# A change to a kernel

A Trainium2 kernel in raw Bass. Each change is traced through the code before it is run; then its result is given, and at the end why.

## The inputs

The reference program's inputs, by name, type and shape:

~~~text
x: float32 [6250, 256]
src: int32 [106250]
dst: int32 [106250]
L0_gnn_W1: float32 [256, 64]
L0_gnn_b1: float32 [64]
L0_gnn_W2: float32 [64, 1024]
L0_gnn_b2: float32 [1024]
L0_ffn_gate_w: float32 [256, 16]
L0_ffn_gate_b: float32 [16]
L0_ffn_w1: float32 [16, 256, 512]
L0_ffn_b1: float32 [16, 512]
L0_ffn_w2: float32 [16, 512, 256]
L0_ffn_b2: float32 [16, 256]
L0_ffn_gamma: float32 [256]
L0_ffn_beta: float32 [256]
~~~

## The kernel

This version passes the check below. Parts that the changes do not touch are left out, as marked.

~~~python
import concourse.bass as bass
from concourse import mybir
from contextlib import ExitStack
P = 128
N, C = 6250, 256
EDGES = 106250
HID = 64
E, F = 16, 512
NT = -(-N // P)
LAST = N - (NT - 1) * P
EPS = 1e-5
EC = EDGES // P
ETAIL = EDGES - EC * P
GC = 32
NCH = 832
# ... lines 16 to 25 left out
GT = 7
# ... lines 27 to 31 left out
NDG = len(DG)
# ... lines 33 to 46 left out
CAP = 6400
MT = (2 * N + E * (P - 1)) // P
XROWS = E * CAP
WCOLS = 2 * C * F // P
W2COLS = C * F // P
W1BUFS = 4
XW = C + 5
XBUFS, OBUFS, HBUFS = 4, 11, 14
SOON, SOON_G, SOLO = 13, 3, 2
XNBUFS = 3
X_AT = E * WCOLS * 4 - 2 * GT * C * 4
TRASH = 2 * NT * P
assert MT <= P and N + P <= CAP
assert sum(n for _, n in DG[:SOON_G + 1]) * 2 * P - E * (P - 1) >= SOON * P and SOON <= E and SOON_G < NDG - 1
assert all((n * DIV_MUL) >> DIV_SHIFT == n // LOD for n in range(PAD_DST + 1)) and HD * LOD == NT * P >= N
assert NG * GC == NCH and NG % 2 == 0 and NGT * GT == NT and sum(n for _, n in DG) == sum(n for _, n in FG) == NT
def build(nc, x, src, dst, gW1, gb1, gW2, gb2, gate_w, gate_b, w1, b1, w2, b2, gamma, beta, out):
    fp32, bf16, fp16 = mybir.dt.float32, mybir.dt.bfloat16, mybir.dt.float16
    i32, u32 = mybir.dt.int32, mybir.dt.uint32
    ALU = mybir.AluOpType
    ACT = mybir.ActivationFunctionType
    AX = mybir.AxisListType
    ds = bass.ds
    ctx = ExitStack()
    with ctx:
        def sb(name, shape, dt):
            return ctx.enter_context(nc.sbuf_tensor(name, shape, dt))
        def sem(name):
            return ctx.enter_context(nc.semaphore(name))
        key_rows = nc.dram_tensor("key_rows", (3, NCH, P), fp16, kind="Internal").ap()
        dis_lin = nc.dram_tensor("dis_lin", (NT * P,), fp32, kind="Internal").ap()
        xs = nc.dram_tensor("xs", (XROWS + P, XW), fp32, kind="Internal").ap()
        ys = nc.dram_tensor("ys", (TRASH + MT * P, C), fp32, kind="Internal").ap()
        W = sb("W", [P, E * WCOLS], fp32)
        XH = sb("XH", [P, NT, C], fp32)
        RB = 14336
        R = sb("R", [P, RB // 4], fp32)
        def carve(base, start):
            at = [start]
            def take(dims, dt):
                size = {fp32: 4, i32: 4, u32: 4, bf16: 2, fp16: 2}[dt]
                n = size
                for d in dims:
                    n *= d
                n = -(-n // 4) * 4
                v = base[:, at[0] // 4:(at[0] + n) // 4]
                if dt != fp32:
                    v = v.bitcast(dt)
                at[0] += n
                if len(dims) == 2:
                    v = v.rearrange("p (a b) -> p a b", a=dims[0])
                elif len(dims) == 3:
                    v = v.rearrange("p (a b c) -> p a b c", a=dims[0], b=dims[1])
                elif len(dims) == 4:
                    v = v.rearrange("p (a b c d) -> p a b c d", a=dims[0], b=dims[1], c=dims[2])
                return v
            return take, at
        EARLY = 4
        EARLY_W2 = EARLY * WCOLS // W2COLS
        take, at = carve(W, EARLY * WCOLS * 4)
# ... lines 107 to 130 left out
        take, at = carve(W, ints)
# ... lines 132 to 137 left out
        take, at = carve(R, 0)
# ... lines 139 to 151 left out
        D_AT = E * W2COLS * 4 + W1BUFS * 2 * F * 4
        take, at = carve(W, D_AT)
# ... lines 154 to 158 left out
        take, at = carve(W, X_AT)
        x_in = take([2, GT, C], fp32)
        take, at = carve(W, X_AT)
        W1S = [take([2, F], fp32) for _ in range(W1BUFS - 1)] + [bra0.rearrange("p a b c -> p (a b c)").rearrange("p (k f) -> p k f", k=2)]
        gamma_bc = take([C], fp32)
        beta_bc = take([C], fp32)
        assert at[0] <= E * WCOLS * 4
        take, at = carve(W, X_AT)
        gW2_rows = take([4 * C], fp32)
        take, at = carve(R, 0)
        zrows = take([XW], fp32)
# ... lines 170 to 172 left out
        assert at[0] <= RB
        take, at = carve(R, XW * 4)
        X3 = take([XBUFS, XW], fp32)
        XT3 = take([2, 2, P], fp32)
        HT3 = take([2, 4, P], fp32)
        ratio = take([XBUFS], fp32)
        denom = take([XBUFS], fp32)
        share = take([XBUFS], fp32)
        first = take([XBUFS], fp32)
        weight = take([XBUFS], fp32)
        home = take([HBUFS], i32)
        O_more = [take([C], fp32) for _ in range(2)]
        assert at[0] <= RB
# ... lines 186 to 191 stand in the diff
        take, at = carve(W, 0)
        y_two = [take([FT, 2, C], fp32) for _ in range(YBUFS)]
# ... lines 194 to 201 left out
        assert at[0] <= X_AT
        ident = sb("ident", [P, P], fp32)
        identb = sb("identb", [P, P], bf16)
        upper = sb("upper", [P, P], bf16)
        onesb = sb("onesb", [P, P], bf16)
        zerob = sb("zerob", [P, P], bf16)
        iota_p = sb("iota_p", [P, 1], fp32)
# ... lines 209 to 215 left out
        take, at = carve(gW2_all, 0)
        Z1 = take([2, C], fp32)
        Z3 = take([2, C], fp32)
        assert at[0] <= 4 * C * 4
        take, at = carve(gW2_all, 0)
        fin_k = take([SOON, E], fp32)
        posk = take([SOON], fp32)
        assert at[0] <= 4 * C * 4
# ... lines 224 to 227 left out
        b1T = sb("b1T", [P, E, 4], fp32)
# ... lines 229 to 233 left out
        assert len(O3) == OBUFS
        ones1 = sb("ones1", [P, 1], fp32)
# ... lines 236 to 241 stand in the diff
        wts = sb("wts", [P, NT], fp32)
        vcol = sb("vcol", [P, 2], fp32)
        th = sb("th", [HID, 1], fp32)
        mv2 = sb("mv2", [P, GT, 2], fp32)
        st2 = sb("st2", [P, GT, 6], fp32)
        logit = sb("logit", [P, GT, E], fp32)
        top = sb("top", [P, GT, 8], fp32)
        topi = sb("topi", [P, GT, 8], u32)
        SLOT = sb("SLOT", [P, NT, 2], fp32)
        oh = sb("oh", [P, 2, GT, E], fp32)
        cnt_in = sb("cnt_in", [P, GT + 1, E], bf16)
        posq = sb("posq", [P, GT, E], fp32)
        prodq = sb("prodq", [P, GT, E], fp32)
# ... lines 255 to 272 stand in the diff
        taken = sb("taken", [P, E], fp32)
        steps16 = sb("steps16", [P, E], fp32)
        PS = ctx.enter_context(nc.psum_tensor("PS", [P, 8, 512], fp32))
        def wt2(e_col, j):
            return W[:, ds(e_col + j * C, C)]
        def load_expert(eng, e, done):
            eng.dma_start(W[:, e * W2COLS:(e + 1) * W2COLS].rearrange("p (j h) -> p j h", j=4),
                          w2[e].rearrange("(j p) h -> p j h", j=4)).then_inc(done, 16)
        weights_in = sem("weights_in")
        def linker(eng, signal, start=0):
            state = [start, 0]
            def link(ins):
                state[1] += 1
                ins.then_inc(signal, 1)
                eng.wait_ge(signal, state[0] + state[1])
            def rebase(base):
                state[0], state[1] = base, 0
# ... lines 290 to 292 left out
        def wait_past(eng, signal, count):
            if not isinstance(count, int) or count > 0:
                eng.wait_ge(signal, count)
# ... lines 296 to 353 left out
        z_ready = sem("z_ready")
        sig_ready = sem("sig_ready")
# ... lines 356 to 362 stand in the diff
        turned1 = sem("turned1")
        affined = sem("affined")
# ... lines 365 to 372 left out
        xn_sent = [sem(f"xn_sent{b}") for b in range(XNBUFS)]
# ... lines 374 to 377 left out
        masked2 = sem("masked2")
        counted = sem("counted")
# ... lines 380 to 385 stand in the diff
        tab_ready = sem("tab_ready")
        tab_turned = sem("tab_turned")
        tables_out = sem("tables_out")
        soon_out = sem("soon_out")
        def x_loads(g):
# ... lines 391 to 405 stand in the diff
        mm2_done = sem("mm2_done")
        ratio_ready = sem("ratio_ready")
        denom_ready = sem("denom_ready")
        share_ready = sem("share_ready")
        first_ready = sem("first_ready")
# ... lines 411 to 414 left out
        o_ready = sem("o_ready")
        o_sent = [sem(f"o_sent{b}") for b in range(OBUFS)]
        beta_added = sem("beta_added")
        y_in = [sem(f"y_in{b}") for b in range(YBUFS)]
        y_summed = sem("y_summed")
        def y_sum(g, j):
            return PS[:, 4 * (g % 2) + j // 2, (j % 2) * C:(j % 2 + 1) * C]
        def y_loads(g):
            return 16 * (g // YBUFS + 1) + (16 if g == NFG - 1 else 0)
        def stores(g):
# ... lines 425 to 433 left out
        def wait_out(eng, g):
            if g in FADD:
                eng.wait_ge(out_added[FADD.index(g)], 16)
            else:
                eng.wait_ge(out_sent[g % SBUFS], stores(g))
# ... lines 439 to 441 left out
        with nc.Block() as block:
            @block.gpsimd
            def _(pool):
# ... lines 445 to 448 left out
                pool.iota(iota2, pattern=[[1, P], [0, 2]], base=0, channel_multiplier=0,
                          allow_small_or_imprecise_dtypes=True).then_inc(iotas_set, 1)
                made = [0]
                def const(ins):
                    ins.then_inc(consts_set, 1)
                    made[0] += 1
                const(pool.memset(ident[:, :], 0.0))
                const(pool.memset(identb[:, :], 0.0))
                const(pool.memset(zerob[:, :], 0.0))
                pool.wait_ge(consts_set, made[0])
                for m in (identb, ident):
                    const(pool.affine_select(out=m[:, :], in_=m[:, :], compare_op=ALU.not_equal, fill=1.0,
                                             base=0, pattern=[[-1, P]], channel_multiplier=1))
                const(pool.memset(upper[:, :], 1.0))
                const(pool.memset(onesb[:, :], 1.0))
# ... lines 464 to 477 stand in the diff
                                         base=0, pattern=[[1, P]], channel_multiplier=-1))
                const(pool.affine_select(out=rowmask[:, :], in_=rowmask[:, :], compare_op=ALU.is_gt, fill=0.0,
                                         base=LAST, pattern=[[0, 1]], channel_multiplier=-1))
                assert made[0] == N_CONSTS
                link = linker(pool, pool_step)
                pool.iota(colA, pattern=[[1, KA], [0, KB]], base=0, channel_multiplier=0,
                          allow_small_or_imprecise_dtypes=True).then_inc(pool_step, 1)
                pool.iota(colB, pattern=[[0, KA], [1, KB]], base=0, channel_multiplier=0,
                          allow_small_or_imprecise_dtypes=True).then_inc(pool_step, 1)
                pool.iota(colJ, pattern=[[1, NT]], base=0, channel_multiplier=0,
                          allow_small_or_imprecise_dtypes=True).then_inc(pool_step, 1)
                link.state[1] += 3
                link(pool.iota(iota_p[:, :], pattern=[[0, 1]], base=0, channel_multiplier=1,
                               allow_small_or_imprecise_dtypes=True))
                link(nc.gpsimd.tensor_scalar(mA, iota_p[:, :], LOD - 0.5, -4.0, ALU.is_gt, ALU.mult))
                link(nc.gpsimd.tensor_scalar(mB, iota_p[:, :], LOD + KA - 0.5, -4.0, ALU.is_gt, ALU.mult))
                link(nc.gpsimd.tensor_scalar(keyp[:, :], mA, LOD / 4.0, iota_p[:, :], ALU.mult, ALU.add))
                link(nc.gpsimd.tensor_scalar(keyp[:, :], mB, KA / 4.0, keyp[:, :], ALU.mult, ALU.add))
                link(nc.gpsimd.tensor_tensor(mA, mA, mB, ALU.subtract))
                link(nc.gpsimd.tensor_scalar(penA, colA, keyp[:, :], None, ALU.is_equal))
                link(nc.gpsimd.tensor_scalar(penB, colB, keyp[:, :], None, ALU.is_equal))
# ... lines 499 to 507 left out
                nc.gpsimd.tensor_scalar(sel[:, 0:1], iota_p[:, :], HD - 0.5, None, ALU.is_lt).then_inc(tables_set, 1)
                nc.gpsimd.tensor_scalar(sel[:, 1:2], iota_p[:, :], HD - 0.5, None, ALU.is_gt).then_inc(tables_set, 1)
                pool.wait_ge(acc_done, 1)
                nc.gpsimd.memset(zrows, 0.0).then_inc(zrows_set, 1)
                pool.wait_ge(zrows_set, 1)
                nc.gpsimd.memset(zrows[:, C + 2:C + 3], -1.0).then_inc(zrows_set, 1)
                pool.wait_ge(zrows_set, 2)
                nc.gpsimd.memset(zrows[:, C + 4:C + 5], 1.0e6).then_inc(zrows_set, 1)
                def scatter(g, j):
                    rows = LAST if DG[g][0] + j == NT - 1 else P
                    for k in range(2):
                        nc.gpsimd.indirect_dma_start(
                            out=xs[:, :], out_offset=bass.IndirectOffsetOnAxis(ap=slot_i[0:rows, g % XNBUFS, j, k:k + 1], axis=0),
                            in_=xn[0:rows, g % XNBUFS, j, :], in_offset=None).then_inc(xn_sent[g % XNBUFS], 16)
# ... lines 522 to 531 left out
                pool.wait_ge(slots_ready, NDG)
# ... lines 533 to 550 left out
            def _(sp):
# ... lines 552 to 574 left out
                def load_x(g):
                    t, n = DG[g]
                    full = n if g < NDG - 1 else n - 1
# ... lines 578 to 581 left out
                    if g == NDG - 1:
# ... lines 583 to 595 left out
                    load_expert(sp, e, weights_in)
                for g in range(2, NDG):
# ... lines 598 to 612 stand in the diff
                    sp.dma_start(W1S[t % W1BUFS].rearrange("p k f -> p (k f)"),
# ... lines 614 to 619 stand in the diff
                for t in range(MT):
# ... lines 621 to 627 stand in the diff
                        sp.wait_ge(kept_ready, t + 1)
                        sp.wait_ge(home_ready, t + 1)
                        if t + XBUFS == SOON:
                            for b in range(XNBUFS):
# ... lines 632 to 637 stand in the diff
                        sp.dma_start(out[t0 * P:(t0 + n) * P, :].rearrange("(t p) c -> p t c", p=P),
                                     XH[:, t0:t0 + n, :]).then_inc(base_stored, 16)
                sp.wait_ge(mm2_done, MT)
                for b in range(OBUFS):
                    sp.wait_ge(o_sent[b], 16 * ((MT - 1 - b) // OBUFS + 1))
# ... lines 643 to 672 left out
            def _(act):
# ... lines 674 to 681 left out
                act.activation(dhi, hi_i, ACT.Copy).then_inc(dst_split, 1)
                act.wait_ge(dst_ints, 2)
                act.activation(da, tmp_i, ACT.Copy).then_inc(dst_split, 1)
                act.wait_ge(dst_ints, 3)
                act.activation(db, hi_i, ACT.Copy).then_inc(dst_split, 1)
                for s in range(3):
                    act.wait_ge(rows_turned, s + 1)
                    turned = PS[:, B_ROWS + s, :].bitcast(bf16).rearrange("p (b m) -> p b m", m=P)
                    act.activation(rowsT[:, s, 0:BLK - 1, :], turned[:, 0:BLK - 1, :], ACT.Copy).then_inc(rows_copied, 1)
                    act.activation(rowsT[0:64, s, BLK - 1, :], turned[0:64, BLK - 1, :], ACT.Copy).then_inc(rows_copied, 1)
# ... lines 692 to 725 left out
                act.activation(sd[:, :], lnsq, ACT.Copy).then_inc(sq_done, 1)
                act.wait_ge(src_ints, 2)
                act.activation(slo, tmp_i, ACT.Copy).then_inc(src_split, 1)
                act.activation(shi, hi_i, ACT.Copy).then_inc(src_split, 1)
                act.wait_ge(gb2_in, 32)
                act.activation(gW2_sb[:, :].rearrange("h (k j p) -> h k j p", k=2, j=4),
                               gW2_rows[0:HID, :].rearrange("h (k p j) -> h k j p", k=2, j=4), ACT.Copy).then_inc(gW2_turned, 1)
# ... lines 733 to 744 left out
                act.activation(disT[0:HD, :], PS[0:HD, B_DIS, 0:LOD], ACT.Copy).then_inc(dis_copied, 1)
# ... lines 746 to 755 left out
                for n in range(NSLOT):
# ... lines 757 to 760 left out
                    act.activation(masked[0:2 * HD, n % 3, :].rearrange("p (h m) -> p h m", h=2),
                                   PS[0:2 * HD, bank:bank + 2, :], ACT.Relu).then_inc(masked_ready, 1)
# ... lines 763 to 765 left out
                    if n == NSLOT - 8:
                        act.wait_ge(dis_back, 1)
                        act.activation(dis[:, :], PS[:, B_DIS, LOD:LOD + NT], ACT.Copy).then_inc(dis_copied, 1)
# ... lines 769 to 777 left out
                act.activation(vrows[:, :], PS[:, 4, 0:C], ACT.Copy).then_inc(v_rows_copied, 1)
                act.wait_ge(v_turned, 1)
                act.activation(vcol[:, :], PS[:, 2, 0:2], ACT.Copy).then_inc(v_copied, 1)
# ... lines 781 to 800 left out
                def normalise(g):
                    t, n = DG[g]
                    act.wait_ge(norm2, g + 1)
                    if g >= XNBUFS:
                        act.wait_ge(xn_sent[g % XNBUFS], sends(g - XNBUFS))
                    act.activation(xn[:, g % XNBUFS, 0:n, C + 4], tokc[:, t:t + n], ACT.Copy)
                    def copy_turned(b):
# ... lines 808 to 811 left out
                        act.activation(xnT[:, 2 * b:2 * b + m], PS[:, 6, 0:m * C].rearrange("p (j k m) -> p j k m", j=m, k=2),
                                       ACT.Copy).then_inc(turned2_read, 1)
                    for j in range(n):
                        act.activation(xn[:, g % XNBUFS, j, 0:C], XH[:, t + j, :], ACT.Identity, bias=nmr[:, t + j:t + j + 1],
# ... lines 816 to 833 left out
                for g in range(2, NDG):
                    root2(g)
                    normalise(g)
# ... lines 837 to 852 stand in the diff
                                   ).then_inc(ratio_ready, 1)
                def relu(t, e):
                    u = t % 2
# ... lines 856 to 862 stand in the diff
                def keep(t):
                    b = t % XBUFS
                    act.wait_ge(first_ready, t + 1)
# ... lines 866 to 884 stand in the diff
                act.activation(warm[:, 1:2], ones1[:, :], ACT.Sqrt)
# ... lines 886 to 903 left out
            def _(pe):
# ... lines 905 to 912 left out
                pe.wait_ge(consts_set, N_CONSTS)
                pe.wait_ge(dst_split, 4)
                for s, values in enumerate((dlo, da, db)):
                    turned = PS[:, B_ROWS + s, :].bitcast(bf16).rearrange("p (b m) -> p b m", m=P)
                    for b in range(BLK):
                        cols = min(P, NCH - b * P)
# ... lines 919 to 928 left out
                nc.tensor.transpose(PS[0:LOD, B_G, 0:HD], degT[0:HD, :], ident[0:HD, 0:HD]).then_inc(deg_turned, 1)
                pe.wait_ge(dis_ready, 1)
                nc.tensor.transpose(PS[0:HD, B_DIS, 0:LOD], disA[0:LOD, :], ident[0:LOD, 0:LOD]).then_inc(dis_turned, 1)
                pe.wait_ge(table_ready, 1)
                pe.wait_ge(tables_set, N_TABLES)
                def rows_of(n):
# ... lines 935 to 939 left out
                    for h in range(2):
                        at = (8 * i + 4 * h) * P
# ... lines 942 to 944 left out
                def values_of(n):
# ... lines 946 to 949 left out
                    for c in range(8):
                        at = 2 * (8 * i + c)
# ... lines 952 to 966 left out
                for n in range(NSLOT):
# ... lines 968 to 972 left out
                    if n == NSLOT - 12:
                        pe.wait_ge(dis_in, 16)
                        pe.wait_ge(dis_copied, 1)
                        nc.tensor.transpose(PS[:, B_DIS, LOD:LOD + NT], disR[0:NT, :], ident[0:NT, 0:NT]).then_inc(dis_back, 1)
# ... lines 977 to 981 left out
                nc.tensor.transpose(PS[:, 7, 0:E * 4], b1_rows[:, :], ident[0:E * 4, 0:E * 4]).then_inc(b1_turned, 1)
# ... lines 983 to 1008 left out
                for k in range(2):
                    for j in range(4):
                        at = (4 * k + j) * P
# ... lines 1012 to 1060 left out
                def prefix(g):
                    t, n = DG[g]
                    pe.wait_ge(counted, g + 1)
                    pe.wait_ge(x_added, GCH[min(g + 1, NDG - 1)][-1] + 1)
# ... lines 1065 to 1095 left out
                for g in range(2, NDG):
                    if g + 2 < NDG:
                        turn1(GCH[g + 2][0])
                    if g + 1 < NDG:
                        back(GCH[g + 1][0])
                    turn2(g, 0)
                    if g + 2 < NDG:
# ... lines 1103 to 1109 left out
                    if g + 1 < NDG:
                        back(GCH[g + 1][1])
# ... lines 1112 to 1137 stand in the diff
                    if t >= 2:
                        pe.wait_ge(relu_act, t - 1)
                    if t >= 2 + SOLO:
                        pe.wait_ge(relu_dve, t - 1 - SOLO)
                    for j in range(4):
                        for k in range(2):
                            last = nc.tensor.matmul(PS[:, 2 + 2 * u + j // 2, (j % 2) * P:(j % 2 + 1) * P], W1S[b][:, k, j * P:(j + 1) * P],
                                                    XT3[:, u, k, :], start=(k == 0), stop=(k == 1))
                    last.then_inc(mm1_done, 1)
                def down(t, e):
                    u = t % 2
                    pe.wait_ge(relu_act, t + 1)
                    if t >= SOLO:
                        pe.wait_ge(relu_dve, t + 1 - SOLO)
                    if t >= 1:
                        pe.wait_ge(o_ready, t)
                    for j in range(4):
                        last = nc.tensor.matmul(PS[:, 6, 0:C], HT3[:, u, j, :], wt2(e * W2COLS, j),
                                                start=(j == 0), stop=(j == 3))
                    last.then_inc(mm2_done, 1)
# ... lines 1158 to 1174 stand in the diff
                        turn_tables()
                down(MT - 1, e_next)
                for g in range(NFG):
# ... lines 1178 to 1181 left out
                    for j in range(n):
                        for k in range(2):
                            last = nc.tensor.matmul(y_sum(g, j), ident[:, :], y_two[g % YBUFS][:, j, k, :],
# ... lines 1185 to 1187 left out
            def _(dve):
# ... lines 1189 to 1193 left out
                link(nc.vector.scalar_tensor_tensor(dlo, hi_i, -float(LOD), dst_i, ALU.mult, ALU.add))
# ... lines 1195 to 1226 left out
                def select(g):
# ... lines 1228 to 1230 left out
                    nc.vector.tensor_scalar(oh_t[0:KT, g % 2, :], keys[0:KT, g % 2, :], keyp[0:KT, :], None,
                                            ALU.is_equal).then_inc(oht_ready, 1)
# ... lines 1233 to 1248 left out
                for g in range(NG):
# ... lines 1250 to 1261 left out
                    for k in range(2):
                        ins = nc.vector.tensor_tensor(weighted[u][:, :, k * NT:(k + 1) * NT, :], oh_hi[u][:, :, 0:NT, :],
# ... lines 1264 to 1313 left out
                def route(g):
# ... lines 1315 to 1323 left out
                    if g >= XNBUFS:
                        dve.wait_ge(xn_sent[u], sends(g - XNBUFS))
# ... lines 1326 to 1339 left out
                    nc.vector.tensor_tensor(cnt_in[:, GT - n:GT, :], oh[:, 0, 0:n], oh[:, 1, 0:n], ALU.add).then_inc(counted, 1)
                def place(g):
# ... lines 1342 to 1346 left out
                    link(nc.vector.tensor_tensor(carry[:, :], AT[g][:, n * E:(n + 1) * E], carry[:, :], ALU.add))
                    dve.sem_inc(prefix_read, 1)
                    for k in range(2):
                        link(nc.vector.tensor_tensor(prodq[:, 0:n, :], oh[:, k, 0:n], posq[:, 0:n, :], ALU.mult))
                        link(nc.vector.tensor_reduce(SLOT[:, t:t + n, k:k + 1].rearrange("p t o -> p (t o)"),
                                                     prodq[:, 0:n, :], AX.X, ALU.add))
# ... lines 1353 to 1361 left out
                def fill_soon():
                    link(nc.vector.tensor_tensor(p16[:, :], carry[:, :], ecap[:, :], ALU.subtract))
                    link(nc.vector.tensor_copy(cnti[:, :], p16[:, :]))
# ... lines 1365 to 1367 left out
                    link(nc.vector.tensor_tensor(fin_k, full.unsqueeze(1).to_broadcast([P, SOON, E]),
                                                 iota16[:, 0:SOON].unsqueeze(2).to_broadcast([P, SOON, E]), ALU.is_le))
                    link(nc.vector.tensor_reduce(et_bc[:, 0:SOON], fin_k, AX.X, ALU.add))
                    dve.sem_inc(soon_out, 1)
# ... lines 1372 to 1378 stand in the diff
                    link(nc.vector.tensor_scalar(p16[:, :], full, float(SOON), None, ALU.min))
                    link(nc.vector.tensor_copy(taken[:, :], p16[:, :]))
                    link(nc.vector.tensor_tensor(taken[:, 1:E], p16[:, 1:E], p16[:, 0:E - 1], ALU.subtract))
                    link(nc.vector.tensor_scalar(steps16[:, :], taken[:, :], -1.0, None, ALU.mult))
                    link(nc.vector.tensor_tensor(steps16[:, 0:E - 1], taken[:, 1:E], taken[:, 0:E - 1], ALU.subtract))
                link(nc.vector.tensor_copy(carry[:, :], ecap[:, :]))
# ... lines 1385 to 1398 left out
                for g in range(2, NDG):
# ... lines 1400 to 1402 left out
                    if g + 1 < NDG:
# ... lines 1404 to 1406 left out
                    if g + 1 < NDG:
                        widest(GCH[g + 1][1])
                    place(g - 1)
                    if g - 1 == SOON_G:
                        fill_soon()
# ... lines 1412 to 1417 stand in the diff
                    link(nc.vector.tensor_copy(cnti[:, :], p16[:, :]))
# ... lines 1419 to 1426 stand in the diff
                def tables_c():
                    link(nc.vector.tensor_reduce(et[:, 0:1], fin16[:, :], AX.X, ALU.add))
                    link(nc.vector.tensor_tensor(nt16[:, :], nt16[:, :], steps16[:, :], ALU.subtract))
# ... lines 1430 to 1476 stand in the diff
                def share_of(t):
                    b = t % XBUFS
# ... lines 1479 to 1483 left out
                    nc.vector.tensor_scalar(weight[:, b:b + 1], first[:, b:b + 1], ratio[:, b:b + 1], share[:, b:b + 1],
                                            ALU.max, ALU.mult).then_inc(weight_ready, 1)
                def base_of(t, e):
                    b = t % XBUFS
# ... lines 1488 to 1491 left out
                    nc.vector.scalar_tensor_tensor(Z3[:, t % 2, :], b2_bc[:, ds(e, 1), :].rearrange("p o c -> p (o c)"),
                                                   weight[:, b:b + 1], Z1[:, t % 2, :], ALU.mult, ALU.add).then_inc(base_ready, 1)
                def weigh_out(t):
                    u, b, o = t % 2, t % XBUFS, t % OBUFS
# ... lines 1496 to 1498 left out
                        dve.wait_ge(o_sent[o], 16 * (t // OBUFS))
                    nc.vector.scalar_tensor_tensor(O3[o], PS[:, 6, 0:C], weight[:, b:b + 1], Z3[:, t % 2, :],
# ... lines 1501 to 1513 stand in the diff
                        if t >= 1:
                            home_of(t + 1)
# ... lines 1516 to 1528 left out
                weigh_out(MT - 1)
# ... lines 1530 to 1545 left out
                def times_gamma(g, lo, hi):
# ... lines 1547 to 1550 left out
                    ins = nc.vector.tensor_tensor(scaled[g % SBUFS][:, lo:hi], y_hat[g % 2][:, lo:hi],
# ... lines 1552 to 1591 left out
~~~

## The check

Each version is built for the chip and then run in the instruction-level simulator with its race detector on. The run must end, and the outputs must be finite and agree with the reference within bounds. A version can fail by a data race, a semaphore race, a deadlock, NaN or inf, wrong values, a read of memory that it has not written, or a refusal by the build. The simulator fills memory that was never written with NaN and refuses most reads of bytes that still belong to an earlier tile. The race detector takes semaphore waits and drains, with what follows from them, as order. Queue order serves between TensorE's matmuls and transposes, except in the row-tile case below; on another engine it does not order a compute instruction's write after an earlier compute instruction's read, whatever the distance. It also counts as data races, when nothing orders them, two engines on one PSUM bank and 32-partition quadrant, reads included; two matmuls from different row tiles of one tiling mode into one bank and quadrant; and two Pool instructions in which different Q7 cores both read or both write the same 16 partitions, the cores being counted from each operand's start partition. A wait on an engine's compute instruction covers its earlier compute instructions. Most reads of SBUF or PSUM bytes last written under another tensor's name are refused, padding included.

## Change 1, to the kernel above

~~~diff
--- before.py
+++ after.py
@@ -186,6 +186,10 @@
         take, at = carve(W, D_AT + 4 * XNBUFS * GT * XW)
         O3 = [take([C], fp32) for _ in range(OBUFS - 4)] + [O_last] + O_more
         assert at[0] <= D_AT + 4 * (XNBUFS * GT * XW + GT * 2 * P)
+        XB_U = (NDG - 3) % XNBUFS
+        take, at = carve(W, D_AT + 4 * XB_U * GT * XW)
+        XB3 = take([XBUFS, 4, C // 4], fp32)
+        assert at[0] <= D_AT + 4 * (XB_U + 1) * GT * XW
         take, at = carve(W, E * W2COLS * 4)
         b2_bc = take([E, C], fp32)
         assert at[0] <= D_AT
@@ -236,6 +240,7 @@
         sd = sb("sd", [P, NT], fp32)
         dis = sb("dis", [P, NT], fp32)
         tmpa = sb("tmpa", [P, NT], fp32)
+        tmpb = sb("tmpb", [P, NT], fp32)
         table = sb("table", [P, 2 * HD], fp16)
         sel = sb("sel", [P, 2], fp16)
         keyp = sb("keyp", [P, 1], fp32)
@@ -255,18 +260,16 @@
         carry = sb("carry", [P, E], fp32)
         ecap = sb("ecap", [P, E], fp32)
         slot_i = sb("slot_i", [P, XNBUFS, GT, 2], i32)
-        ends16 = sb("ends16", [P, E], fp32)
-        again = sb("again", [P, MT], fp32)
+        pad_i = sb("pad_i", [1, E], i32)
         cnti = sb("cnti", [P, E], i32)
         nt16 = sb("nt16", [P, E], fp32)
         cum = sb("cum", [P, 2, E], fp32)
         fin16 = sb("fin16", [P, E], fp32)
         p16 = sb("p16", [P, E], fp32)
-        et = sb("et", [P, 6], fp32)
+        et = sb("et", [P, 4], fp32)
         tokc = sb("tokc", [P, NT], fp32)
         trash = sb("trash", [P, MT], fp32)
         et_diag = sb("et_diag", [P, P], bf16)
-        again_diag = table[:, :].bitcast(bf16)
         et_bc = sb("et_bc", [P, P], fp32)
         tile_e = sb("tile_e", [1, P], i32)
         tile_r = sb("tile_r", [1, P], i32)
@@ -356,7 +359,7 @@
         coef_ready = sem("coef_ready")
         b1_turned = sem("b1_turned")
         B_DEG, B_ACC, B_G, B_ROWS, B_DIS, B_R = 0, 0, 1, 2, 3, 4
-        N_CONSTS = 17
+        N_CONSTS = 16
         N_TABLES = 3
         NSLOT = 4 * NG
         xin_in = [sem("xin_in0"), sem("xin_in1")]
@@ -380,6 +383,7 @@
         prefixed = sem("prefixed")
         prefix_read = sem("prefix_read")
         slots_ready = sem("slots_ready")
+        pads_ready = sem("pads_ready")
         pads_in = sem("pads_in")
         zrows_set = sem("zrows_set")
         rstd2 = sem("rstd2")
@@ -391,15 +395,18 @@
             return 16 * (g // 2 + 1) + (16 if g == NDG - 1 else 0)
         def sends(g):
             return 16 * 2 * sum(DG[h][1] for h in range(g % XNBUFS, g + 1, XNBUFS))
+        def pad_row(eng, e):
+            row = eng.value_load(pad_i[0:1, e:e + 1], min_val=0, max_val=XROWS - P)
+            eng.dma_start(xs[ds(row, P), :], zrows).then_inc(pads_in, 16)
         TA = [PS[:, 2 * u:2 * u + 2, :].rearrange("p b c -> p (b c)").rearrange("p (j k m) -> p j k m", k=2, m=P) for u in range(2)]
         AT = [PS[:, 5, 2 * P:3 * P]] * (NDG - 1) + [PS[:, 7, 2 * P:3 * P]]
         TB = PS[:, 4:6, :].rearrange("p b c -> p (b c)").rearrange("p (t c) -> p t c", c=C)
         x3_in = [sem(f"x3_in{b}") for b in range(XBUFS)]
+        ROWS_IN = 16 * 5
         w1_in = [sem(f"w1_in{b}") for b in range(W1BUFS)]
         rows_in = sem("rows_in")
         b2_in = sem("b2_in")
         x_turned = sem("x_turned")
-        xt_copied = sem("xt_copied")
         mm1_done = sem("mm1_done")
         relu_act = sem("relu_act")
         relu_dve = sem("relu_dve")
@@ -464,14 +471,13 @@
                 const(pool.memset(rowmask[:, :], 1.0))
                 const(pool.memset(ones1[:, :], 1.0))
                 const(pool.memset(cnt_in[:, :, :], 0.0))
-                const(pool.memset(again[:, 0:SOON], 0.0))
                 const(pool.iota(tokc[:, :], pattern=[[2 * P, NT]], base=1, channel_multiplier=2,
                                 allow_small_or_imprecise_dtypes=True))
                 const(pool.iota(trash[:, :], pattern=[[P, MT]], base=TRASH, channel_multiplier=1,
                                 allow_small_or_imprecise_dtypes=True))
                 const(pool.iota(iota16[:, :], pattern=[[1, E]], base=0, channel_multiplier=0,
                                 allow_small_or_imprecise_dtypes=True))
-                const(pool.iota(ecap[:, :], pattern=[[CAP, E]], base=P, channel_multiplier=0,
+                const(pool.iota(ecap[:, :], pattern=[[CAP, E]], base=0, channel_multiplier=0,
                                 allow_small_or_imprecise_dtypes=True))
                 pool.wait_ge(consts_set, made[0])
                 const(pool.affine_select(out=upper[:, :], in_=upper[:, :], compare_op=ALU.is_gt, fill=0.0,
@@ -598,15 +604,17 @@
                     load_x(g)
                     if g == 2:
                         sp.dma_start(b2_bc, b2.rearrange("e c -> (e c)").partition_broadcast(P)).then_inc(b2_in, 16)
-                        sp.wait_ge(zrows_set, 3)
-                        for e in range(E):
-                            sp.dma_start(xs[e * CAP:e * CAP + P, :], zrows).then_inc(pads_in, 16)
-                        sp.dma_start(xs[XROWS:XROWS + P, :], zrows).then_inc(pads_in, 16)
+                sp.wait_ge(zrows_set, 3)
+                sp.dma_start(xs[XROWS:XROWS + P, :], zrows).then_inc(pads_in, 16)
                 sp.wait_ge(soon_out, 3)
                 sp.wait_ge(returned, len(CH))
                 sp.wait_ge(x_added, len(CH))
                 def load(t):
                     row = sp.value_load(tile_r[0:1, t:t + 1], min_val=0, max_val=XROWS)
+                    for a in range(4):
+                        sp.dma_start(XB3[32 * a:32 * a + 32, t % XBUFS],
+                                     xs[ds(row, P), a * (C // 4):(a + 1) * (C // 4)].rearrange("(b i) c -> i b c", b=4)
+                                     ).then_inc(x3_in[t % XBUFS], 16)
                     sp.dma_start(X3[:, t % XBUFS, :], xs[ds(row, P), :]).then_inc(x3_in[t % XBUFS], 16)
                 def load_w1(t):
                     e = sp.value_load(tile_e[0:1, t:t + 1], min_val=0, max_val=E - 1)
@@ -614,6 +622,7 @@
                                  w1[ds(e, 1)].rearrange("o (p k) f -> p (o k f)", k=2)).then_inc(w1_in[t % W1BUFS], 16)
                 for g in range(SOON_G - XNBUFS + 1, SOON_G + 1):
                     sp.wait_ge(xn_sent[g % XNBUFS], sends(g))
+                sp.wait_ge(xn_sent[XB_U], sends(NDG - 3))
                 for t in range(XBUFS):
                     load(t)
                     load_w1(t)
@@ -621,7 +630,7 @@
                     if t + W1BUFS < MT:
                         sp.wait_ge(mm1_done, t + 1)
                         if t + W1BUFS == SOON:
-                            sp.wait_ge(tables_out, 4)
+                            sp.wait_ge(tables_out, 3)
                         load_w1(t + W1BUFS)
                     if t + XBUFS < MT:
                         sp.wait_ge(x_turned, t + 1)
@@ -632,6 +641,10 @@
                                 sp.wait_ge(xn_sent[b], sends(max(g for g in range(NDG) if g % XNBUFS == b)))
                             sp.wait_ge(pads_in, 16 * (E + 1))
                         load(t + XBUFS)
+                    if 2 <= t < 6:
+                        sp.wait_ge(pads_ready, 1)
+                        pad_row(sp, 2 * t - 4)
+                        pad_row(sp, 2 * t - 3)
                     if t >= 68 and t % 4 == 0 and (t - 68) // 4 < len(FADD):
                         t0, n = FG[FADD[(t - 68) // 4]]
                         sp.wait_ge(beta_added, NT)
@@ -837,16 +850,9 @@
                     for q in GCH[g + 2] if g + 2 < NDG else ():
                         affine(q)
                 act.wait_ge(soon_out, 3)
-                def copy_x(t):
-                    u = t % 2
-                    act.wait_ge(x_turned, t + 1)
-                    if t >= 2:
-                        act.wait_ge(mm1_done, t - 1)
-                    act.activation(XT3[:, u], PS[:, u, 0:C].rearrange("p (k m) -> p k m", k=2), ACT.Copy
-                                   ).then_inc(xt_copied, 1)
                 def ratio_of(t):
                     b = t % XBUFS
-                    act.wait_ge(x3_in[b], 16 * (t // XBUFS + 1))
+                    act.wait_ge(x3_in[b], ROWS_IN * (t // XBUFS + 1))
                     if t >= XBUFS:
                         act.wait_ge(weight_ready, t - XBUFS + 1)
                     act.activation(ratio[:, b:b + 1], X3[:, b, C:C + 1], ACT.Exp, bias=X3[:, b, C + 1:C + 2], scale=-1.0
@@ -856,7 +862,7 @@
                     act.wait_ge(mm1_done, t + 1)
                     if t >= 2:
                         act.wait_ge(mm2_done, t - 1)
-                    for j in range(4 if t < SOLO else 2):
+                    for j in range(4 if t < SOLO else 3):
                         last = act.activation(HT3[:, u, j, :], PS[:, 2 + 2 * u + j // 2, (j % 2) * P:(j % 2 + 1) * P], ACT.Relu,
                                               bias=b1T[:, ds(e, 1), j])
                     last.then_inc(relu_act, 1)
@@ -866,19 +872,21 @@
                     if t >= 2:
                         act.wait_ge(base_ready, t - 1)
                     act.activation(Z1[:, t % 2, :], X3[:, b, 0:C], ACT.Copy, scale=first[:, b:b + 1]).then_inc(kept_ready, 1)
-                copy_x(0)
                 act.activation(warm[:, 0:1], ones1[:, :], ACT.Exp)
                 ratio_of(0)
                 for t in range(MT):
                     if t == SOON:
-                        act.wait_ge(tables_out, 4)
+                        act.wait_ge(tables_out, 3)
                     e = act.value_load(tile_e[0:1, t:t + 1], min_val=0, max_val=E - 1)
-                    if t + 1 < MT:
-                        copy_x(t + 1)
                     relu(t, e)
                     if t + 1 < MT:
                         ratio_of(t + 1)
                     keep(t)
+                    if 2 <= t < 6:
+                        act.wait_ge(pads_ready, 1)
+                        act.wait_ge(zrows_set, 3)
+                        pad_row(act, 4 + 2 * t)
+                        pad_row(act, 5 + 2 * t)
                     if t == 6:
                         act.dma_start(gamma_bc, gamma.partition_broadcast(P)).then_inc(rows_in, 16)
                         act.dma_start(beta_bc, beta.partition_broadcast(P)).then_inc(rows_in, 16)
@@ -1112,26 +1120,16 @@
                     gate(g, 2)
                     gate(g, 3)
                 def turn_tables():
-                    pe.wait_ge(tab_ready, 2)
+                    pe.wait_ge(tab_ready, 1)
                     nc.tensor.transpose(PS[0:1, 7, 0:P], et[:, 0:1], ident[:, :])
                     nc.tensor.transpose(PS[0:1, 7, P:2 * P], et[:, 1:2], ident[:, :])
-                    nc.tensor.matmul(PS[:, 7, 2 * P:3 * P], onesb[:, :], et_diag[:, :], start=True, stop=True)
-                    nc.tensor.matmul(PS[:, 7, 3 * P:4 * P], onesb[:, :], again_diag[:, :], start=True, stop=True).then_inc(tab_turned, 1)
+                    nc.tensor.matmul(PS[:, 7, 2 * P:3 * P], onesb[:, :], et_diag[:, :], start=True, stop=True).then_inc(tab_turned, 1)
                 pe.wait_ge(soon_out, 3)
                 pe.wait_ge(affined, len(CH))
                 pe.wait_ge(x_added, len(CH))
-                def turn_x(t):
-                    u, b = t % 2, t % XBUFS
-                    pe.wait_ge(x3_in[b], 16 * (t // XBUFS + 1))
-                    if t >= 2:
-                        pe.wait_ge(xt_copied, t - 1)
-                    cols = X3[:, b, 0:C].rearrange("p (c k) -> p k c", k=2)
-                    for k in range(2):
-                        last = nc.tensor.transpose(PS[:, u, k * P:(k + 1) * P], cols[:, k, :], ident[:, :])
-                    last.then_inc(x_turned, 1)
                 def up(t):
                     u, b = t % 2, t % W1BUFS
-                    pe.wait_ge(xt_copied, t + 1)
+                    pe.wait_ge(x_turned, t + 1)
                     pe.wait_ge(w1_in[b], 16 * (t // W1BUFS + 1))
                     if t == 1:
                         pe.wait_ge(prefix_read, NDG - 1)
@@ -1158,17 +1156,14 @@
                 def expert_of(t):
                     return pe.value_load(tile_e[0:1, t:t + 1], min_val=0, max_val=E - 1)
                 pe.wait_ge(weights_in, 16 * E)
-                turn_x(0)
                 e_next = expert_of(0)
                 for t in range(MT):
                     up(t)
-                    if t + 1 < MT:
-                        turn_x(t + 1)
                     if t == 0:
                         prefix(NDG - 1)
                     if t >= 1:
                         if t == SOON:
-                            pe.wait_ge(tables_out, 4)
+                            pe.wait_ge(tables_out, 3)
                         e_down, e_next = e_next, expert_of(t)
                         down(t - 1, e_down)
                     if t == 4:
@@ -1372,7 +1367,7 @@
                     link(nc.vector.tensor_tensor(fin_k, fin_k, nt16[:, :].unsqueeze(1).to_broadcast([P, SOON, E]), ALU.mult))
                     link(nc.vector.tensor_reduce(posk, fin_k, AX.X, ALU.add))
                     link(nc.vector.tensor_tensor(posk, iota16[:, 0:SOON], posk, ALU.subtract))
-                    link(nc.vector.tensor_scalar(posk, posk, float(P), float(P), ALU.mult, ALU.add))
+                    link(nc.vector.tensor_scalar(posk, posk, float(P), None, ALU.mult))
                     link(nc.vector.scalar_tensor_tensor(posk, et_bc[:, 0:SOON], float(CAP), posk, ALU.mult, ALU.add))
                     nc.vector.tensor_copy(tile_e[:, 0:SOON], et_bc[0:1, 0:SOON]).then_inc(soon_out, 1)
                     nc.vector.tensor_copy(tile_r[:, 0:SOON], posk[0:1, :]).then_inc(soon_out, 1)
@@ -1412,6 +1407,7 @@
                 def last_route():
                     route(NDG - 1)
                     place(NDG - 1)
+                    nc.vector.tensor_copy(pad_i[:, :], carry[0:1, :]).then_inc(pads_ready, 1)
                 def tables_a():
                     link(nc.vector.tensor_tensor(p16[:, :], carry[:, :], ecap[:, :], ALU.subtract))
                     link(nc.vector.tensor_scalar(p16[:, :], p16[:, :], float(P - 1), None, ALU.add))
@@ -1419,8 +1415,6 @@
                     link(nc.vector.tensor_scalar(cnti[:, :], cnti[:, :], LO_BITS, None, ALU.logical_shift_right))
                     link(nc.vector.tensor_copy(nt16[:, :], cnti[:, :]))
                     link(nc.vector.tensor_tensor(nt16[:, :], nt16[:, :], taken[:, :], ALU.subtract))
-                    link(nc.vector.tensor_scalar(ends16[:, :], carry[:, :], 0.0, None, ALU.mult))
-                    link(nc.vector.tensor_tensor(ends16[:, 0:E - 1], carry[:, 1:E], carry[:, 0:E - 1], ALU.subtract))
                 def tables_b():
                     full = cumulate()
                     link(nc.vector.tensor_scalar(fin16[:, :], full, iota_p[:, :], None, ALU.is_le))
@@ -1430,47 +1424,44 @@
                     link(nc.vector.tensor_tensor(p16[:, :], fin16[:, :], nt16[:, :], ALU.mult))
                     link(nc.vector.tensor_reduce(et[:, 2:3], p16[:, :], AX.X, ALU.add))
                     link(nc.vector.scalar_tensor_tensor(et[:, 2:3], iota_p[:, :], taken[:, 0:1], et[:, 2:3], ALU.add, ALU.subtract))
-                    link(nc.vector.tensor_scalar(et[:, 3:4], et[:, 0:1], float(CAP), float(P), ALU.mult, ALU.add))
-                    link(nc.vector.scalar_tensor_tensor(et[:, 5:6], et[:, 2:3], float(P), et[:, 3:4], ALU.mult, ALU.add))
-                    link(nc.vector.tensor_tensor(p16[:, :], fin16[:, :], ends16[:, :], ALU.mult))
-                    link(nc.vector.tensor_reduce(et[:, 4:5], p16[:, :], AX.X, ALU.add))
-                    link(nc.vector.tensor_scalar(et[:, 4:5], et[:, 4:5], carry[:, 0:1], -float(P), ALU.add, ALU.add))
-                    link(nc.vector.tensor_tensor(et[:, 1:2], et[:, 5:6], et[:, 4:5], ALU.min))
-                    link(nc.vector.tensor_tensor(et[:, 5:6], et[:, 5:6], et[:, 1:2], ALU.subtract))
-                    link(nc.vector.tensor_scalar(et[:, 5:6], et[:, 5:6], float(P), None, ALU.min))
+                    link(nc.vector.tensor_scalar(et[:, 3:4], et[:, 0:1], float(CAP), None, ALU.mult))
+                    link(nc.vector.scalar_tensor_tensor(et[:, 1:2], et[:, 2:3], float(P), et[:, 3:4], ALU.mult, ALU.add))
                 def tables_d():
                     link(nc.vector.tensor_scalar(et[:, 3:4], et[:, 0:1], float(E) - 0.5, None, ALU.is_lt))
                     link(nc.vector.tensor_scalar(et[:, 1:2], et[:, 1:2], -float(XROWS), et[:, 3:4], ALU.add, ALU.mult))
                     link(nc.vector.tensor_scalar(et[:, 1:2], et[:, 1:2], float(XROWS), None, ALU.add))
                     link(nc.vector.tensor_scalar(et[:, 0:1], et[:, 0:1], float(E - 1), None, ALU.min))
                     nc.vector.tensor_scalar(et_diag[:, :], identb[:, :], et[:, 0:1], None, ALU.mult).then_inc(tab_ready, 1)
-                    nc.vector.tensor_scalar(again_diag[:, :], identb[:, :], et[:, 5:6], None, ALU.mult).then_inc(tab_ready, 1)
                 def tables_e():
                     m = MT - SOON
                     dve.wait_ge(tab_turned, 1)
                     nc.vector.tensor_copy(tile_e[:, SOON:MT], PS[0:1, 7, 0:m]).then_inc(tables_out, 1)
                     nc.vector.tensor_copy(tile_r[:, SOON:MT], PS[0:1, 7, P:P + m]).then_inc(tables_out, 1)
                     nc.vector.tensor_copy(et_bc[:, SOON:MT], PS[:, 7, 2 * P:2 * P + m]).then_inc(tables_out, 1)
-                    nc.vector.tensor_scalar(again[:, SOON:MT], PS[:, 7, 3 * P:3 * P + m], iota_p[:, :], -1.0e6, ALU.is_gt, ALU.mult
-                                            ).then_inc(tables_out, 1)
+                def turn_x(t):
+                    u, b = t % 2, t % XBUFS
+                    dve.wait_ge(x3_in[b], ROWS_IN * (t // XBUFS + 1))
+                    if t >= 2:
+                        dve.wait_ge(mm1_done, t - 1)
+                    nc.vector.transpose(XT3[:, u].rearrange("p k (b i) -> p k b i", b=4),
+                                        XB3[:, b].rearrange("p b (j k) -> p k b j", k=2)).then_inc(x_turned, 1)
                 def relu(t, e):
                     u = t % 2
                     dve.wait_ge(mm1_done, t + 1)
                     if t >= 2:
                         dve.wait_ge(mm2_done, t - 1)
-                    for j in (2, 3):
-                        last = nc.vector.tensor_scalar(HT3[:, u, j, :], PS[:, 2 + 2 * u + j // 2, (j % 2) * P:(j % 2 + 1) * P],
-                                                       b1T[:, ds(e, 1), j], 0.0, ALU.add, ALU.max)
-                    last.then_inc(relu_dve, 1)
+                    j = 3
+                    nc.vector.tensor_scalar(HT3[:, u, j, :], PS[:, 2 + 2 * u + j // 2, (j % 2) * P:(j % 2 + 1) * P],
+                                            b1T[:, ds(e, 1), j], 0.0, ALU.add, ALU.max).then_inc(relu_dve, 1)
                 def home_of(t):
                     b, h = t % XBUFS, t % HBUFS
-                    dve.wait_ge(x3_in[b], 16 * (t // XBUFS + 1))
+                    dve.wait_ge(x3_in[b], ROWS_IN * (t // XBUFS + 1))
                     if t >= XBUFS:
                         dve.wait_ge(kept_ready, t - XBUFS + 1)
                     if t >= HBUFS:
                         dve.wait_ge(o_sent[(t - HBUFS) % OBUFS], 16 * ((t - HBUFS) // OBUFS + 1))
-                    nc.vector.tensor_scalar(first[:, b:b + 1], X3[:, b, C + 2:C + 3], et_bc[:, t:t + 1], again[:, t:t + 1],
-                                            ALU.is_equal, ALU.add).then_inc(first_ready, 1)
+                    nc.vector.tensor_scalar(first[:, b:b + 1], X3[:, b, C + 2:C + 3], et_bc[:, t:t + 1], None, ALU.is_equal
+                                            ).then_inc(first_ready, 1)
                     dve.wait_ge(first_ready, t + 1)
                     nc.vector.tensor_scalar(home[:, h:h + 1], X3[:, b, C + 4:C + 5], first[:, b:b + 1], trash[:, t:t + 1],
                                             ALU.subtract, ALU.min).then_inc(home_ready, 1)
@@ -1501,13 +1492,16 @@
                                                    ALU.mult, ALU.add).then_inc(o_ready, 1)
                 home_of(0)
                 home_of(1)
+                turn_x(0)
                 last_route()
                 dve.wait_ge(b2_in, 16)
                 share_of(0)
                 for t in range(MT):
                     if t == SOON:
-                        dve.wait_ge(tables_out, 4)
+                        dve.wait_ge(tables_out, 3)
                     e = dve.value_load(tile_e[0:1, t:t + 1], min_val=0, max_val=E - 1)
+                    if t + 1 < MT:
+                        turn_x(t + 1)
                     if t >= SOLO:
                         relu(t, e)
                     if t + 1 < MT:
~~~

### Trace

1. Hunks in order.
- XB3 [P,4,4,64] fp32 is carved over W at slot XB_U of the three 7·261·4 = 7308-byte slots after D_AT.
- tmpb is added; ends16, again and again_diag go; pad_i [1,16] i32 arrives; et shrinks to 4 columns.
- N_CONSTS goes 17→16, one memset is dropped, and the ecap base goes P→0.
- New: pads_ready, pad_row, ROWS_IN = 80. xt_copied is removed.
- SP: head pads are dropped, the trash pad stays. load(t) issues 5 DMAs, with an extra xn_sent wait. tables_out goes 4→3, and pad rows go out at t = 2..5.
- ACT: copy_x is removed, relu takes j = 0..2, and pad rows 8..15 are added.
- PE: turn_x and one table matmul are removed; up waits on x_turned.
- DVE: posk and table arithmetic lose the P offset, pad_i is written, turn_x is a DVE transpose, relu takes only j = 3, and home_of drops again.

2. XB3 space. XB3 takes 4·4·64·4 = 4096 bytes, under 7308, so its assert holds. Does a later group reuse that slot? XB_U = (NDG-3)%3; groups NDG-2 and NDG-1 use the other two slots, so NDG-3 is its last user. `sp.wait_ge(xn_sent[XB_U], sends(NDG-3))` precedes load(0). The carve of xn itself is left out, but the O3 offset `D_AT + 4 * XNBUFS * GT * XW` agrees with it.

3. Transpose layout. Quarter a puts token 32b+i, column 64a+c, on partition 32a+i at [b, c]. With c = 2j+k, block (k,b) is [i,j]. The DVE transposes 32×32 blocks, giving XT3[32a+j, k, 32b+i] = x[token 32b+i, 2(32a+j)+k]. The old `"p (c k) -> p k c"` gave x[m, 2c+k] on partition c, which is the same layout. Source and destination are both SBUF; the Trainium skill gives SBUF as where VectorE transposes go ("VectorE: DVE Perf Modes"); it does not say which dtypes are allowed.

4. Counts on x3_in. Each load adds 5·16 = 80. Tile 0 waits for 80; tile 4 waits for 160. load(4) is issued only after x_turned ≥ 1, kept_ready ≥ 1 and home_ready ≥ 1, and turn_x(0) itself waited for 80, so no two rounds mix. For the last tile, t = 112, the wait is 80·29 = 2320, matching 29 loads into slot 0. XB3 and X3 are both free by then.

5. XT3 reuse. turn_x(2) overwrites u = 0 after `dve.wait_ge(mm1_done, 1)`, so up(0) has read it. up(t) waits x_turned t+1. For the first write, x3_in implies SP's waits on soon_out, returned and x_added. PSUM banks 0 and 1 lose their late user.

6. Removed xt_copied wait before up(0). up(0) writes banks 2 and 3. Could ACT still read them? PE waits `affined, len(CH)` first. Banks 4 and 5 keep `prefix_read, NDG - 1` at t = 1. down(0) waits relu_act 1, which covers earlier ACT reads of bank 6.

7. Possible deadlock. DVE runs home_of(0), home_of(1), turn_x(0), then last_route. turn_x(0) needs SP load(0), which needs scatters up to NDG-3 and SOON_G; their slots are placed inside the earlier group loop. up(0) then runs, and prefix(NDG-1) follows it on PE, so place(NDG-1) can finish. pads_ready then rises before SP and ACT need it at t = 2. No cycle appears.

8. Pads. SP writes experts 2t-4 and 2t-3 for t = 2..5, that is 0..7; ACT writes 4+2t and 5+2t, that is 8..15. With the trash pad this is 17·16 = 16·(E+1), the value waited for at t = 9. The largest row is 15·6400+6250 = 102250, at most XROWS-P = 102272. Count+P ≤ 6378 stays below CAP = 6400. A pad starts at the expert's end, above every scattered row. The SOON tiles are whole tiles of routed rows, so they miss the pads. pad_i is copied after the linked carry update. zrows is covered by zrows_set 3 on both queues.

9. Tables. Tile starts are now e·CAP + 128·pos, matching ecap base 0. A partial tile reads at most 127 rows past the end, all pad rows, where C+2 is -1, so first = 0 and home goes to trash. tables_out gets 3 increments, tab_ready 1. One const was removed, so 16 fits.

10. Relu split. The matmul output for j sits at `PS[:, 2 + 2 * u + j // 2, (j % 2) * P:(j % 2 + 1) * P]`. j = 0 and 1 are in bank 2+2u; j = 2 and 3 are in bank 3+2u. Before the change, ACT read 0 and 1, and DVE read 2 and 3, one bank each. Now, for t ≥ SOLO = 2, ACT runs `range(... else 3)` and DVE takes j = 3. At t = 2, u = 0: ACT reads bank 2, then bank 3 columns 0..127; DVE reads bank 3 columns 128..255, on all partitions.

11. Does anything order the two reads? ACT waits mm1_done 3 and mm2_done 1; DVE waits the same two. Neither waits for the other's relu on this tile: relu_act and relu_dve are waited by PE in down(2) and, later, in up(4). DVE's earlier work at t = 2 is turn_x(3), which waits x3_in and mm1_done 2. ACT's work before relu(2) includes pad-free keep(1), and its first_ready wait concerns tile 1. down(2) needs both relus, so mm2_done 3 cannot order one before the other. The question stays open and becomes a fault: the Trainium skill's PSUM page says ScalarE-read with VectorE-read on one bank and quadrant collides even at disjoint columns.

12. Other tiles. t = 0 and 1 have ACT take all four blocks, so they are clean. t = 3 repeats the pair in bank 5, and every later tile repeats it up to t = 112.

13. Weighing. Layout, counts, pads and tables trace clean. The unordered pair is ACT's j = 2 read and DVE's j = 3 read of bank 3+2u, present from t = 2 on any schedule, and the check counts reads of one bank by two engines as a data race. The forecast is a data race by PSUM bank conflict.

Verdict before the run: it fails with a data race (chance of passing: 4 in 100).

### Result

The version failed with a data race.

~~~text
PsumBankConflict: PSUM bank conflict (core 0): DVE READ(PS) and the earlier Activation READ(PS) both use PSUM bank 3, partitions 0-31, and nothing orders them: the earlier instruction is Activation instruction #485 and engine DVE is only synchronized with Activation instructions through #482.
Prior Instruction I-7796 : ACT Activation out=[dt.float32@R_set+2073:[[3584, 128], [1, 128]]] in=[dt.float32@PS_set+1536:[[4096, 128], [1, 128]], dt.float32@b1T_set:R[Activation_tmp_7794][[64, 128], [4, 1]], 1, 0] func=ActivationFunctionType.Relu  update:S[relu_act]++1
Current Instruction I-23089 : DVE TensorScalarPtr out=[dt.float32@R_set+2201:[[3584, 128], [1, 128]]] in=[dt.float32@PS_set+1664:[[4096, 128], [1, 128]], dt.float32@b1T_set:R[DVE_tmp_23096][[64, 128], [4, 1]], 0] op0=AluOpType.add reverse0=False op1=AluOpType.max reverse1=False apply_transpose=False is_tensor_scalar_addr=False is_scalar_tensor_tensor=False is_tensor_tensor_scan=False negate_second_output=False  update:S[relu_dve]++1
~~~

## Trying a fix

Steps 10 and 11 found this fault. The message's offsets 1536 and 1664 in PS are bank 3, columns 0 and 128: Activation #485 reads j = 2, DVE reads j = 3, with DVE synchronized only through #482. DVE's `relu` needs a wait for ACT's `relu` of that tile, keeping the new split.

~~~diff
--- before.py
+++ after.py
@@ -1451,4 +1451,5 @@
                     if t >= 2:
                         dve.wait_ge(mm2_done, t - 1)
+                    dve.wait_ge(relu_act, t + 1)
                     j = 3
                     nc.vector.tensor_scalar(HT3[:, u, j, :], PS[:, 2 + 2 * u + j // 2, (j % 2) * P:(j % 2 + 1) * P],
~~~

ACT's `relu(t)` raises `relu_act` once, on its j = 2 read, so the count t + 1 orders DVE's read after it. Before that point ACT needs only `first_ready`, `base_ready` and `weight_ready` of earlier tiles, which DVE has already raised, so no cycle appears. For reuse of the bank, `up(t + 2)` already waits for both relus. A later fault, in the pads, tables or values, may still be hidden behind tile 2. Chance of passing: 83 in 100.

The patched version passed the check.

The run confirms that DVE's wait for `relu_act` t + 1 cures the reported conflict (the patched version was not run on a chip). It gives up the overlap of DVE's j = 3 read with ACT's three reads of that tile and keeps the rest of the change. "ACT needs only" is false: `mm1_done`, `mm2_done` and `x3_in`, among others, are also awaited. "Already raised" rests partly on left-out calls of `share_of` and `base_of`.

## Why change 1 failed

The rule comes from the stated check and the Trainium skill's PSUM page, which measured overlapping ScalarE and VectorE reads of one bank and quadrant raising `PSUM_COLLISION`, mostly with wrong data. In the passing kernel, for t ≥ 2, the split of blocks followed the banks, so each reading engine had its own. A chip would be harmed when the reads overlap; no version here was run on one.

The trace in hindsight. The forecast was right, and by the true cause. Step 10 found the shared bank, and step 11 decided the case by showing that nothing orders the two reads.

Step 5's "PSUM banks 0 and 1 lose their late user" holds only for the expert loop, since `y_sum(0, 0)` is still bank 0.

Steps 2 and 7 leaned partly on left-out lines (the `xn` carve, the slot placement). The patched version keeps the XB3, transpose, pad and table changes, and its pass settles those doubts for the simulator.

To carry over. When a change gives a PSUM access to another engine, recompute the bank and quadrant of each access. Check that waits or drains, directly or through a chain, order any two engines' accesses to one bank and quadrant, reads against reads included and even at disjoint columns.
